# A change to a kernel

A Trainium2 kernel in raw Bass. Each change is traced through the code before it is run; then its result is given, and at the end why.

## The inputs

From the reference program:

~~~python
kernel_name = 'mk_gps_d2_gnn_r8_309ef2'
~~~

The reference program's inputs, by name, type and shape:

~~~text
x: float32 [1250, 1024]
src: int32 [20000]
dst: int32 [20000]
edge_type_2: int32 [20000]
L0_gnn_W: float32 [1024, 1024]
L0_gnn_b: float32 [1024]
L0_mix_W_qkv: float32 [1024, 3072]
L0_mix_gamma: float32 [1024]
L0_mix_beta: float32 [1024]
L0_mix_W_out: float32 [1024, 1024]
L0_mix_b_out: float32 [1024]
L0_ffn_w_gate: int32 [384, 1024]
L0_ffn_w_up: int32 [384, 1024]
L0_ffn_w_down: int32 [1024, 384]
L1_gnn_ln_weight: float32 [1024]
L1_gnn_W_rel: float32 [2, 1024, 286]
L1_gnn_W_root: float32 [1024, 286]
L1_gnn_conv_bias: float32 [286]
L1_gnn_wo_weight: float32 [286, 1024]
L1_mix_w_qkv: float32 [3072, 1024]
L1_mix_w_out: float32 [1024, 1024]
L1_mix_b_out: float32 [1024]
L1_ffn_Wg: float32 [1024, 8]
L1_ffn_W1: float32 [8, 1024, 256]
L1_ffn_b1: float32 [8, 256]
L1_ffn_W2: float32 [8, 256, 1024]
L1_ffn_b2: float32 [8, 1024]
~~~

## The kernel

This version passes the check below. Parts that the changes do not touch are left out, as marked.

~~~python
from contextlib import ExitStack
import numpy as np
import concourse.bass as bass
from concourse import mybir
F32 = mybir.dt.float32
F16 = mybir.dt.float16
I16 = mybir.dt.int16
I32 = mybir.dt.int32
U32 = mybir.dt.uint32
ALU = mybir.AluOpType
ACT = mybir.ActivationFunctionType
AX = mybir.AxisListType
NODES, DIM, EDGES = 1250, 1024, 20000
TN, NT = 128, 10
# ... lines 15 to 37 left out
OUTS_AT = [5 * u // 2 + 1 for u in range(4 * NT)]
# ... lines 39 to 42 left out
SLOTS = [("mix0_qkv", 3 * PAIRS // 2), ("gnn0", 4), ("mix0_out", 4), ("ffn_up", 3), ("ffn_down", 1),
         ("gnn1", 3), ("gnn1_out", 1), ("mix1_qkv", PAIRS), ("mix1_out", 4)]
ATT = 6 + 6 * NT
TILES = [("mix0", PAIRS * ATT + PAIRS // 2 * NT), ("gnn0", 4 * NT), ("mix0_out", 4 * NT), ("agg0", 2 * NT), ("ffn_up", 18),
# ... lines 47 to 49 left out
TURNS = [("ln0", NT), ("lnO", NT), ("agg0", 2 * NT), ("ln1", NT), ("ln2", NT), ("gnn1", NT), ("tO", NT), ("ln3", NT)]
# ... lines 51 to 56 left out
SLOT0, TILE0, TURN0 = firsts(SLOTS), firsts(TILES), firsts(TURNS)
# ... lines 58 to 77 left out
def build_program(nc, A, out):
    with ExitStack() as ctx:
# ... lines 80 to 186 left out
        iota_q, before, ones_h, iota_t, ids_h = (c16[:, 0:128], c16[:, 128:256], c16[:, 256:384], c16[:, 384:412],
                                                 c16[:, 412:432])
# ... lines 189 to 423 left out
        def g_unit(pe, u):
            T = TILE0["gnn0"] + u
            wait_ring(pe, T)
            unit(pe, SLOT0["gnn0"] + u // NT, u, ps[0:TN, T % 4, 0:256], XTh, XTl, u % NT)
# ... lines 428 to 437 left out
        def out_loop(eng, stage, tile_stage, body):
            n0, T0 = SLOT0[stage], TILE0[tile_stage]
# ... lines 440 to 455 left out
        def v0_pe_one(pe, d, T, i):
            n = SLOT0["mix0_qkv"] + 3 * d
# ... lines 458 to 474 left out
        def weights_high(act, n):
            act.wait_ge(slot_begun, n)
            act.wait_ge(w_loaded, 16 * n + 16)
            w = wst[:, 0:2048]
            nc.scalar.activation(wh[n % 2][:, 0:2048], w, ACT.Copy, scale=WS).then_inc(w_high, 1)
            act.wait_ge(w_high, 2 * n - 3)
            nc.scalar.activation(w, w, ACT.Copy, scale=WS).then_inc(w_high, 1)
        def v0_act(act, d, T):
            if d >= 2:
                act.wait_ge(p_used, (d - 1) * 120)
            for i in range(NT):
                v0_act_one(act, d, T, i)
                if i == 1:
                    weights_high(act, 3 * d + 1)
# ... lines 489 to 496 left out
        def qk0_pe(pe, p, T):
            n = SLOT0["mix0_qkv"] + 3 * (p // 2) + 1 + p % 2
# ... lines 499 to 509 left out
        def qk0_act(act, p, T):
            for j in range(2):
                for c, (off, w) in enumerate(CH):
# ... lines 513 to 516 left out
                    if t == 1:
                        weights_high(act, 3 * (p // 2) + 2 + p % 2)
# ... lines 519 to 532 left out
        def attn_tile(p):
            return TILE0["mix0"] + NT + 12 + 66 * p + NT * ((p + 1) // 2) if p < PAIRS - 1 else TILE0["gnn0"] - 60
# ... lines 535 to 687 left out
        def _(pe):
# ... lines 689 to 715 left out
            for st in range(NST):
                s, b = st // 2 % 3, st % 3
                if st >= 3:
                    pe.wait_ge(rows_out, st - 2)
                for q in range(2):
                    pe.wait_ge(oh_ready, st * 2 + q + 1)
                    at = st % 2 * 2 + q
# ... lines 723 to 726 left out
                if st in OUTS_AT:
                    u = OUTS_AT.index(st)
                    if u >= 2:
                        pe.wait_ge(evac, T0 + u - 1)
                    unit(pe, SLOT0["mix0_out"] + u // NT, u, out_bank(u), OT0h, OT0l, u % NT)
# ... lines 732 to 757 left out
            def ffn_up(u, h):
                i, c = UP[u]
                n, (off, w) = SLOT0["ffn_up"] + i, CH[c]
# ... lines 761 to 789 left out
            n0, T0, r0 = SLOT0["gnn1"], TILE0["gnn1"], TURN0["ln2"]
            def down(i):
                n = SLOT0["ffn_down"]
# ... lines 793 to 833 left out
            n = SLOT0["gnn1_out"]
            gemm_nodes(pe, n, TILE0["gnn1_out"], TILE0["gnn1_out"], n % 2, yTh, yTl, 3, 512, 2)
            T0 = TILE0["mix1"]
            def qkv1(p, T, b, s):
                pe.wait_ge(w_split, p + (SLOT0["mix1_qkv"] + 1))
# ... lines 839 to 864 left out
            n0, r0, r3 = SLOT0["mix1_out"], TURN0["tO"], TURN0["ln3"]
# ... lines 866 to 936 left out
            def up(t, e):
                pe.wait_ge(blk_loaded[min(t, NE - 1)], 16)
                pe.wait_ge(xt_hi, t + 1)
                pe.wait_ge(xt_lo, t + 1)
                if t >= 1:
                    pe.wait_ge(u_hi, t)
                    pe.wait_ge(u_lo, t)
                def w(at):
                    return WB[:, bass.ds(e, 1), at:at + HE].rearrange("p a n -> p (a n)")
                o, x = ps[:, 0, 0:HE], xT[t % 2]
                nc.tensor.matmul(o, pick_e[:, 0, t:t + 1].to_broadcast([128, 128]), b1s, start=True, stop=False)
                for k in range(KD):
                    nc.tensor.matmul(o, x[:, 0, k], w(k * HE), start=False, stop=False)
                    nc.tensor.matmul(o, x[:, 0, k], w(2048 + k * HE), start=False, stop=False)
                    m = nc.tensor.matmul(o, x[:, 1, k], w(k * HE), start=False, stop=(k == KD - 1))
                m.then_inc(u_done, 1)
            def hidden_turn(t):
                pe.wait_ge(u_hi, t + 1)
                pe.wait_ge(u_lo, t + 1)
                if t >= 1:
                    pe.wait_ge(ht_hi, t)
                    pe.wait_ge(ht_lo, t)
                for b in range(2):
                    for k in range(2):
                        m = nc.tensor.transpose(psh16[:, (2 * b + k) * 128:(2 * b + k + 1) * 128],
                                                hr[t % 2][:, b, k * 128:(k + 1) * 128], ident_h)
                m.then_inc(ht_done, 1)
            def down(t, e, c):
                pe.wait_ge(ht_hi, t + 1)
                pe.wait_ge(ht_lo, t + 1)
                if t >= 1:
                    pe.wait_ge(y_out[c], t)
                def w(at):
                    return WB[:, bass.ds(e, 1), at:at + 512].rearrange("p a n -> p (a n)")
                o, h = ps[:, 2 + c, :], hT[t % 2]
                nc.tensor.matmul(o, pick_e[:, 1, t:t + 1].to_broadcast([128, 128]), b2s[:, c * 512:(c + 1) * 512],
                                 start=True, stop=False)
                for k in range(2):
                    hi, lo = 4096 + k * DIM + c * 512, 6144 + k * DIM + c * 512
                    nc.tensor.matmul(o, h[:, 0, k], w(hi), start=False, stop=False)
                    nc.tensor.matmul(o, h[:, 0, k], w(lo), start=False, stop=False)
                    m = nc.tensor.matmul(o, h[:, 1, k], w(hi), start=False, stop=(k == 1))
                m.then_inc(y_made, 1)
            pe.wait_ge(blk_ready, 1)
            pe.wait_ge(b2_split, 1)
            e, e1 = block_of(0), block_of(1)
            rows_turn(0)
            up(0, e)
            rows_turn(1)
            hidden_turn(0)
            for t in range(MT):
                if t + 2 < MT:
                    rows_turn(t + 2)
                if t + 1 < MT:
                    up(t + 1, e1)
                down(t, e, 0)
                e2 = block_of(t + 2) if t + 2 < MT else None
                if t + 1 < MT:
                    hidden_turn(t + 1)
                down(t, e, 1)
                e, e1 = e1, e2
        @block.scalar
        def _(act):
            T0 = TILE0["mix0"]
            for i in range(2):
                norm_one(act, "ln0", i)
            for i in range(NT + 3):
                if i < NT:
                    copy_one(act, "ln0", i, XTh, XS)
                    if i + 2 < NT:
                        norm_one(act, "ln0", i + 2)
                if i >= 3:
                    v0_act_one(act, 0, T0, i - 3)
            qk0_act(act, 0, T0 + NT)
            mix0(act, v0_act, qk0_act, attn_act)
            r0 = TURN0["lnO"]
            def norm(i):
                norm_one(act, "lnO", i, O0, z_normed)
            def g_high(u):
                act.wait_ge(evac, TILE0["gnn0"] + u + 1)
                if u >= 4:
                    act.wait_ge(g_saved[u % 4], 16 * (u // 4))
# ... lines 1019 to 1024 stand in the diff
                act.wait_ge(turn_done, r0 + i + 1)
# ... lines 1026 to 1031 stand in the diff
                act.wait_ge(oh_used, st * 2 + 2)
# ... lines 1033 to 1038 stand in the diff
                    i = j * 2 + s
                    act.wait_ge(t_ready, i + 1)
                    act.wait_ge(mm_done, i * 2 + (T0 - 2))
                    nc.scalar.activation(ATh[s], t32, ACT.Copy).then_inc(at_hi, 1)
            act.wait_ge(bc_saved, 48)
            for i in range(2):
                norm_one(act, "ln1", i, to=z1)
            for i in range(4):
                copy_one(act, "ln1", i, XTh, XS)
                norm_one(act, "ln1", i + 2, to=z1)
            for u in range(9):
                T = TILE0["ffn_up"] + 2 * u
                w = CH[UP[u][1]][1]
                act.wait_ge(mm_done, T + 1)
                if u >= 2:
                    act.wait_ge(h_done, u - 1)
                nc.scalar.activation(sg[u % 2][:, 0:w], ps[:, T % 4, 0:w], ACT.Silu,
                                     scale=1.0 / (127.0 * XS)).then_inc(sg_ready, 1)
                if u < 3:
                    for i in (4 + 2 * u, 5 + 2 * u):
                        copy_one(act, "ln1", i, XTh, XS)
                        if i + 2 < NT:
                            norm_one(act, "ln1", i + 2, to=z1)
            for i in range(NT):
                if i >= 2:
                    copy_one(act, "ln2", i - 2, XTh, XS)
                    act.wait_ge(zx_added, i - 1)
                norm_one(act, "ln2", i)
                act.wait_ge(z_ready, Z0["ln2"] + i + 1)
                nc.scalar.activation(bcast[0], z[i % 2][:, 0:DIM], ACT.Square,
                                     accum_out=ssq[:, i:i + 1]).then_inc(sq_done, 1)
            for i in (NT - 2, NT - 1):
                copy_one(act, "ln2", i, XTh, XS)
            T0 = TILE0["gnn1"] + NT
            for r in range(NREL):
                for i in range(NT):
                    T = T0 + r * NT + i
                    act.wait_ge(mm_done, T + 1)
                    act.wait_ge(h_done, 9)
                    if r + i == 0:
                        act.wait_ge(rn_ready, 1)
                    nc.scalar.activation(Hh[r][:, i, 0:FF], ps[0:TN, T % 4, 0:FF], ACT.Copy,
                                         scale=rn[:, 1, i:i + 1]).then_inc(h_hi, 1)
            with act.Fori(0, NT // 2) as q:
                for r in range(NREL):
                    act.wait_ge(c_loaded[r], q * 16 + 16)
                    act.wait_ge(mm_done, q * 4 + (TILE0["gnn1"] + 3 * NT + 2 * r - 2))
                    nc.scalar.activation(Bh[r], Bi[r], ACT.Copy).then_inc(c_hi, 1)
            act.wait_ge(y_min, 1)
            nc.scalar.activation(ye, ye, ACT.Exp).then_inc(y_exp, 1)
            r0 = TURN0["gnn1"]
            for i in range(NT):
                act.wait_ge(turn_done, r0 + i + 1)
                nc.scalar.activation(yTh[:, :, i * TN:(i + 1) * TN], turn_view(i % 2, 3), ACT.Copy,
                                     scale=YS).then_inc(turn_hi, 1)
            def soft(T, b, E, s, view):
                e = s
                act.wait_ge(mm_done, T + 1)
                if not isinstance(E, int) or E >= 2:
                    act.wait_ge(k_done, E - 1)
                nc.scalar.activation(view(er[e]), view(ps[:, b % 4, :]), ACT.Relu,
                                     scale=1.0 / (XS * WS)).then_inc(e_relu, 1)
                act.wait_ge(evac, T + 1)
                nc.scalar.activation(view(er[2 + e]), view(er[2 + e]), ACT.Exp).then_inc(e_exp, 1)
            pairs1(act, lambda p, T, b, s: soft_tiles(soft, p, T, b, s), lambda p, T, b, s: None)
            act.wait_ge(evac, TILE0["mix1_out"])
            for i in range(NT):
                copy_one(act, "tO", i, XTh, OS1)
            act.wait_ge(b2_split, 1)
            def copy3(i):
                act.wait_ge(turn_done, TURN0["ln3"] + i + 1)
                if i >= 3:
                    act.wait_ge(gate_done, i - 2)
                nc.scalar.activation(XM[i % 3][0].rearrange("p (b k) n -> p b k n", b=2), turn_view(i % 2), ACT.Copy,
                                     scale=XS).then_inc(turn_hi, 1)
            for i in range(NT):
                if i >= 2:
                    copy3(i - 2)
                    act.wait_ge(xr_ready, i - 1)
                norm_one(act, "ln3", i)
# ... lines 1119 to 1162 left out
        def _(pool):
# ... lines 1164 to 1188 left out
            def split_begin(n, width, scale):
                if not isinstance(n, int) or n >= 2:
                    pool.wait_ge(slot_begun, n)
                if scale == 1.0:
                    pool.wait_ge(w_float, n - SLOT0["ffn_up"] + 1)
                else:
                    pool.wait_ge(w_loaded, 16 * n + 16)
            def split_gain(width):
                w = wst[:, 0:width].rearrange("p (k n) -> p k n", k=KD)
                ch.link(g.tensor_tensor(w, w, lnw[:, :].unsqueeze(2).to_broadcast([128, KD, FF]), ALU.mult))
            def split_scale(width):
                w = wst[:, 0:width]
                ch.link(g.tensor_tensor(w, w, units[:, 2:3].to_broadcast([128, width]), ALU.mult))
            def split_high(s, width):
                ch.link(g.tensor_tensor(wh[s][:, 0:width], wst[:, 0:width],
                                        units[:, 3:4].to_broadcast([128, width]), ALU.mult))
            def split_low(s, width):
                g.tensor_tensor(wl[s][:, 0:width], wst[:, 0:width], wh[s][:, 0:width], ALU.subtract).then_inc(w_split, 1)
            def split(n, s, width, scale=WS):
                split_begin(n, width, scale)
                if width == KD * FF:
                    split_gain(width)
                if scale != 1.0:
                    split_scale(width)
                split_high(s, width)
                split_low(s, width)
            def split_loop(n0, count, width):
                with pool.Fori(0, count // 2) as j:
                    ch.enter(j, 4)
                    for s in range(2):
                        split(j * 2 + (n0 + s), (n0 + s) % 2, width)
                ch.leave(count // 2)
            def norm_pool(stage):
                for i in range(NT):
                    norm_scale(pool, ch, stage, i)
            def add_bias(n, bias):
                pool.wait_ge(b_loaded, 16 * n)
                for i in range(NT):
                    g.tensor_tensor(X[:, i], X[:, i], bias, ALU.add).then_inc(x_biased, 1)
            for i in range(NT):
                norm_scale(pool, ch, "ln0", i)
                if i == 1:
                    split_begin(0, 2048, WS)
                    split_scale(2048)
                if i == 2:
                    split_high(0, 2048)
                if i == 4:
                    split_low(0, 2048)
            def piece(p):
                s = p % 2
                pool.wait_ge(pw_loaded[s], 16 * (p // 2) + 16)
                ch.link(g.tensor_tensor(pst[s], pst[s], units[:, 2:3].to_broadcast([128, PIECE]), ALU.mult))
                if p >= 2:
                    pool.wait_ge(pw_saved[s], 32 * (p // 2))
                ch.link(g.tensor_tensor(psh[s], pst[s], units[:, 3:4].to_broadcast([128, PIECE]), ALU.mult))
                g.tensor_tensor(psl[s], pst[s], psh[s], ALU.subtract).then_inc(pw_split, 1)
            split(1, 1, 2048)
            def low_part(n):
                pool.wait_ge(w_high, 2 * n - 2)
                split_low(n % 2, 2048)
            for n in range(2, 12):
                low_part(n)
                if n == 2:
                    for k in pieces_of(1):
                        piece(k)
                    pool.wait_ge(e_pos, 1)
                    pool.wait_ge(e_clear, 16)
                for t in range((n - 2) * ET // 10, (n - 1) * ET // 10):
                    g.indirect_dma_start(edges_d, bass.IndirectOffsetOnAxis(pos[:, t:t + 1], 0),
                                         rec[:, t, :], None).then_inc(e_moved, 16)
                if n in AFTER_SLOT:
                    for k in pieces_of(AFTER_SLOT[n]):
                        piece(k)
            low_part(12)
            for k in pieces_of(PAIRS - 1):
                piece(k)
            pool.wait_ge(b_loaded, 32)
            def scale(i):
                norm_scale(pool, ch, "lnO", i)
            def gain(i):
                v = z[i % 2][:, 0:DIM]
                pool.wait_ge(z_normed, i + 1)
                g.tensor_tensor(v, v, bcast[0], ALU.mult).then_inc(z_gained, 1)
            scale(0)
            scale(1)
            gain(0)
            pool.wait_ge(fold_out, NGR)
# ... lines 1276 to 1293 stand in the diff
                pool.wait_ge(at_hi, i + 1)
                g.tensor_tensor(ATl[i % 2], t32, ATh[i % 2], ALU.subtract).then_inc(at_lo, 1)
                pool.wait_ge(b_loaded, 48)
                pool.wait_ge(xr_loaded[i], 32)
                pool.wait_ge(evac, TILE0["agg0"])
                g.tensor_tensor(X[:, i], X[:, i], bias_o, ALU.add).then_inc(x_biased, 1)
                if i >= 1:
                    norm_scale(pool, ch, "ln1", i - 1)
                if i == 3:
                    split_begin(20, 2048, 1.0)
                    split_high(0, 2048)
                if i == 4:
                    split_low(0, 2048)
                if i == 6:
                    pool.wait_ge(w_float, 2)
                    split_high(1, 2048)
                if i == 7:
                    split_low(1, 2048)
            norm_scale(pool, ch, "ln1", NT - 1)
            split(22, 0, 2048, scale=1.0)
            split(23, 1, 3072, scale=1.0)
            def residual(i):
                pool.wait_ge(z_ready, Z0["ln2"] + i + 1)
                g.tensor_tensor(X[:, i], X[:, i], z[i % 2][:, 0:DIM], ALU.add).then_inc(zx_added, 1)
            pool.wait_ge(lnw_loaded, 16)
            for i in range(NT + 1):
                if i < NT:
                    norm_scale(pool, ch, "ln2", i)
                if i == 0:
                    split_begin(24, KD * FF, WS)
                if i == 1:
                    split_gain(KD * FF)
                if i == 3:
                    split_scale(KD * FF)
                if i == 5:
                    split_high(0, KD * FF)
                if i == 7:
                    split_low(0, KD * FF)
                if i >= 1:
                    residual(i - 1)
            pool.wait_ge(ms_ready, 1)
            g.tensor_tensor(ssq[:, :], ssq[:, :], halves[:, :], ALU.pow).then_inc(ms_root, 1)
            split(25, 1, KD * FF)
            split(26, 0, KD * FF)
            split(27, 1, 3072)
            split_loop(28, 8, 3072)
            split(36, 0, 2048)
            add_bias(4, bcast[1])
            for n in (37, 38, 39):
                split(n, n % 2, 2048)
            for i in range(NT):
                norm_scale(pool, ch, "ln3", i)
            out2 = out.rearrange("n (c d) -> (n c) d", c=2)
            def gather(t):
                if t >= NG:
                    pool.wait_ge(xt_done, t - NG + 1)
                g.indirect_dma_start(xg[t % NG].rearrange("p b n -> p (b n)"), None, rows_d,
                                     bass.IndirectOffsetOnAxis(idx[:, t:t + 1], 0)).then_inc(xg_loaded[t % NG], 16)
            def add_rows(t, c):
                pool.wait_ge(y_out[c], t + 1)
                if t >= 1:
                    pool.wait_ge(summed[c], 16 * t)
                g.indirect_dma_start(out2, bass.IndirectOffsetOnAxis(idx2[:, c, t:t + 1], 0),
                                     yo[t % 3][:, c * 512:(c + 1) * 512], None,
                                     compute_op=ALU.add).then_inc(summed[c], 16)
            pool.wait_ge(idx_ready, 1)
            for s in range(2):
                pool.wait_ge(xr_saved[s], 16 * (NT // 2))
            for t in range(NG - 1):
                gather(t)
            pool.wait_ge(sc_ready, 1)
            pool.wait_ge(stored, 16 * NT)
            for t in range(MT):
                if t + NG - 1 < MT:
                    gather(t + NG - 1)
                for c in range(2):
                    add_rows(t, c)
        @block.sync
        def _(sp):
            for j, n in enumerate(("src", "dst", "edge_type_2")):
# ... lines 1374 to 1404 left out
            def load_slot(n):
                if n < SLOT0["gnn0"]:
                    load(sp, n, wst[:, 0:2048], A["w_mix0"][n])
                else:
                    load(sp, n, wst[:, 0:2048], A["w_gnn0"][n - SLOT0["gnn0"]])
# ... lines 1410 to 1448 left out
            for n in (17, 18, 19):
                load(sp, n, wst[:, 0:2048], A["w_out0"][n - SLOT0["mix0_out"]])
            load(sp, SLOT0["ffn_up"], wsti[:, 0:2048], A["w_up0"][0])
# ... lines 1452 to 1459 left out
            for n in (21, 22):
                load(sp, n, wsti[:, 0:2048], A["w_up0"][n - SLOT0["ffn_up"]])
            load(sp, SLOT0["ffn_down"], wsti, A["w_down0"][0])
            load(sp, SLOT0["gnn1"], wst[:, 0:KD * FF], A["w_gnn1"][0])
            sp.wait_ge(mm_done, TILE0["gnn1"])
            sp.dma_start(cbias, A["L1_gnn_conv_bias"].unsqueeze(0).to_broadcast([TN, FF])).then_inc(l_loaded, 16)
            for n in (25, 26):
                load(sp, n, wst[:, 0:KD * FF], A["w_gnn1"][n - SLOT0["gnn1"]])
            sp.wait_ge(w_split, SLOT0["gnn1_out"])
# ... lines 1469 to 1477 left out
            with sp.Fori(0, PAIRS) as i:
                load(sp, i + SLOT0["mix1_qkv"], wst, one(A["w_mix1"][bass.ds(i, 1)]))
            load(sp, SLOT0["mix1_out"], wst[:, 0:2048], A["w_out1"][0])
            sp.wait_ge(evac, TILE0["mix1_out"])
            sp.dma_start(bcast[1], A["L1_mix_b_out"].unsqueeze(0).to_broadcast([TN, DIM])).then_inc(b_loaded, 16)
            for n in (37, 38, 39):
                load(sp, n, wst[:, 0:2048], A["w_out1"][n - SLOT0["mix1_out"]])
# ... lines 1485 to 1513 left out
        def _(dve):
# ... lines 1515 to 1604 left out
            T0 = TILE0["gnn0"]
# ... lines 1606 to 1647 left out
            def add_rows(st):
                off = dve.value_load(st_offi[0:1, st:st + 1], min_val=0, max_val=(NBK - 1) * HP)
                dve.wait_ge(rows_out, st + 1)
                if st >= 1:
                    dve.wait_ge(b_free, st)
                rows = flat[:, bass.ds(off, BW)]
                v.tensor_tensor(rows, rows, rw[st % 4], ALU.add).then_inc(b_free, 1)
# ... lines 1655 to 1660 left out
            for st in range(NST):
                if st % 2 == 0 and st // 2 + 2 < NST // 2:
                    hot(st // 2 + 2)
                if st in OUTS_AT:
                    u = OUTS_AT.index(st)
# ... lines 1666 to 1670 left out
                add_rows(st)
# ... lines 1672 to 2109 left out
~~~

## The check

Each version is built for the chip and then run in the instruction-level simulator with its race detector on. The run must end, and the outputs must be finite and agree with the reference within bounds. A version can fail by a data race, a semaphore race, a deadlock, NaN or inf, wrong values, a read of memory that it has not written, or a refusal by the build. The simulator fills memory that was never written with NaN and refuses most reads of bytes that still belong to an earlier tile.

## Change 1, to the kernel above

~~~diff
--- before.py
+++ after.py
@@ -1019,6 +1019,7 @@
                 nc.scalar.activation(gstage[u % 4][:, 0], gtmp[u % 2], ACT.Copy, scale=GS).then_inc(g_hi, 1)
             for i in range(2):
                 norm(i)
+            weights_high(act, 13)
             for i in range(NT):
                 for u in range(4 * i, 4 * i + 4):
                     g_high(u)
@@ -1026,6 +1027,8 @@
                 nc.scalar.activation(nodes_of(OT0h, i), turn_view(i % 2), ACT.Copy, scale=OS0).then_inc(turn_hi, 1)
                 if i + 2 < NT:
                     norm(i + 2)
+                if i in (2, 5, 7):
+                    weights_high(act, 14 + i // 3)
             for r in range(4):
                 act.wait_ge(g_saved[r], 16 * NT)
             for st in range(NST):
@@ -1033,6 +1036,8 @@
                 if st >= 4:
                     act.wait_ge(b_free, st - 3)
                 nc.scalar.activation(rw[st % 4], pb[st % 3][0:TN, 0:BW], ACT.Copy).then_inc(rows_out, 1)
+                if st - 1 in (OUTS_AT[0], OUTS_AT[NT], OUTS_AT[2 * NT]):
+                    weights_high(act, 17 + OUTS_AT.index(st - 1) // NT)
             T0, r0 = TILE0["agg0"], TURN0["agg0"]
             with act.Fori(0, NT // 2) as j:
                 for s in range(2):
@@ -1276,18 +1281,17 @@
             g.iota(iota_n, pattern=[[1, BW]], base=0, channel_multiplier=0,
                    allow_small_or_imprecise_dtypes=True).then_inc(iota_ready, 1)
             gain(1)
+            low_part(13)
             for i in range(2, NT):
-                if i % 2 == 0:
-                    n = SLOT0["gnn0"] + i // 2
-                    split(n, n % 2, 2048)
                 scale(i)
                 gain(i)
+                if i in (4, 7, 9):
+                    low_part(13 + i // 3)
             pool.wait_ge(mm_done, TILE0["mix0_out"])
             pool.wait_ge(z_ready, Z0["lnO"] + NT)
             g.memset(Bc[:, NT:NB].rearrange("p a b -> p (a b)").bitcast(F32), 0.0).then_inc(bc_clear, 1)
-            split(17, 1, 2048)
-            for n in (18, 19):
-                split(n, n % 2, 2048)
+            for n in (17, 18, 19):
+                low_part(n)
             pool.wait_ge(deg_ready, 1)
             g.tensor_tensor(deg[:, 0], deg[:, 0], halves[:, :], ALU.pow).then_inc(dis_ready, 1)
             for i in range(NT):
~~~

### Trace

1. The diff, hunk by hunk.
- ACT, after `norm(0)`, `norm(1)`: `weights_high(act, 13)`. It touches `wst`, `wh[1]` and `w_high`, and waits on `slot_begun` and `w_loaded`.
- ACT, loop over i: `weights_high(act, 14 + i // 3)` at i = 2, 5, 7.
- ACT, loop over st: `weights_high(act, 17 + OUTS_AT.index(st - 1) // NT)` after the `rows_out` activation.
- Pool: `low_part(13)` after `gain(1)`. The four `split` calls at even i go, and `low_part(13 + i // 3)` comes at i = 4, 7, 9.
- Pool: `split(17)`, `split(18)`, `split(19)` become `low_part`.

2. Slot numbers. `low_part(12)` and the sync loop `for n in (17, 18, 19)` with `SLOT0["mix0_out"]` fit PAIRS = 8: qkv has slots 0..11, gnn0 12..15, mix0_out 16..19 and ffn_up starts at 20. The old pool calls at i = 2, 4, 6, 8 gave n = 13, 14, 15, 16. The new ACT calls give 13, then 14+0 = 14, 14+1 = 15, 14+2 = 16. The pool gives 13, then 13+1 = 14, 13+2 = 15, 13+3 = 16. `OUTS_AT` is 5u//2+1, so its entries 0, 10, 20 are 1, 26, 51. ACT acts at st = 2, 27, 52 with 17+0, 17+1, 17+2. Each n from 13 to 19 appears once on each engine, in order.

3. Count of `w_high`. In the passing code, ACT handles n = 2 (p = 0), 3 (p = 1), 4 (d = 1) and onward to 12 (p = 7: 3*3+2+1). Each n adds 2. After the first activation of n the count is 2(n-2)+1 = 2n-3, which is the wait inside the function. After the second it is 2n-2, which is the wait in `low_part`. For n = 13 these are 23 and 24, for n = 19 they are 35 and 36. No number is skipped, so the counts agree. Only ACT increments in the printed lines, and it does so in order.

4. Does ACT overwrite `wh[n % 2]` while PE reads it for slot n-2? `act.wait_ge(slot_begun, n)` is the same wait that `split_begin` used on the pool. `wst` is guarded by `w_loaded >= 16*n+16`. Pool's earlier read of `wh[n % 2]` in `split_low` for n-2 incremented `w_split`, which PE must see before that slot, hence before `slot_begun` reaches n. Closed, with the increment line of `slot_begun` left out but its meaning unchanged.

5. Is the read-write order on `wst` sound? The first activation reads `wst` into `wh`; the second scales it in place after waiting 2n-3, so the first has completed. Pool then waits 2n-2 before `split_low` reads both and writes `wl[n % 2]`. The Trainium skill (PSUM page) says that a semaphore update attached to an engine instruction fires on its completion, and these are attached. `wl` is free for the same reason as `wh`, through ACT's `slot_begun` wait. Closed.

6. Are the values the same? The old path multiplied `wst` by `units[:, 2:3]`, then by `units[:, 3:4]` into `wh`, then subtracted. The new one makes `wh` as Copy with scale WS and `wst` as Copy with scale WS, then subtracts. Slots 2 to 12 already take this route, with the same width 2048 and f32 `wst`. The scale for 13..19 was the default WS, the same. The split stays a high and a low part of WS times the weight.

7. Deadlock at slot 13. ACT waits `slot_begun >= 13`, that is PE begun slot 12 with g unit 0. That needs `w_split` 13, which `low_part(12)` gives before the pool's lnO work. ACT has already issued `norm(0)` and `norm(1)`, so the pool can run `gain(0)` and `gain(1)` and reach `low_part(13)`. The load of 13 was formerly needed before `scale(2)`, when ACT might already have done `g_high(0..3)`; now it must come before `g_high(0)`. Whether the sync queue puts a wait on a g save in front of that load lies in lines 1410 to 1448, which are left out. Nothing printed shows such a wait. This stays a small open risk.

8. Slots 14 to 16.
- n = 14: ACT at i = 2 has run `g_high(11)`, so u = 10 (slot 13) has begun and `slot_begun` is 14. `norm(4)` comes before the call, so the pool's `gain(4)` ends and `low_part(14)` is reached. Slot 14 is first used at u = 20, which ACT needs at i = 5.
- n = 15: at i = 5, u = 20..23 are evacuated, so slot 14 has begun. `norm(7)` precedes the call, pool runs `gain(7)`, then `low_part(15)`. First use is u = 30, needed at ACT's i = 7.
- n = 16: at i = 7, u = 31 is evacuated, `norm(9)` has run, and pool's `gain(9)` leads to `low_part(16)`.
Does ACT ever wait for a scale behind a blocked `low_part`? `norm(5)` at i = 3 needs `scale(5)`, behind `low_part(14)`, whose halves ACT made at the end of i = 2. `norm(8)` at i = 6 needs `scale(8)`, behind `low_part(15)`, made at the end of i = 5. No cycle. These loads are needed no earlier in ACT's progress than before: old split(14) sat before `scale(4)`, which ACT needed at i = 2.

9. Slots 17 to 19.
- st = 2: ACT waits `oh_used >= 6`, so PE is past st = 1, where u = 0 began slot 16. That needed `low_part(16)`, made in step 8. `slot_begun` is 17.
- st = 27: `oh_used >= 56` puts PE past st = 26, where u = 10 began slot 17, made ready by ACT at st = 2. Then st = 52 follows from u = 20 at st = 51 in the same way.
- Slot 19 is used at u = 30, st = 76, well after st = 52.
While ACT sits in the call, PE's direct wait on ACT in this loop is `rows_out >= st - 2`. At st = 27 ACT has already incremented to 28, so PE can go to st = 30 and is past 26.
The printed sync loads for 17..19 are consecutive and wait for nothing visible of a later st. The old load(19) already held that queue until about st = 26, so later per-st work on that queue would have stalled there too.

10. What else sat behind the removed splits? `bc_clear` still precedes 17. `dis_ready` follows `low_part(19)`, which ends after ACT's st = 52, where it formerly followed PE's st = 51. The printed DVE `add_rows` waits only on `rows_out` and `b_free`, so nothing printed needs `dis_ready` inside the loop. The removed `ch.link` calls concern only the pool's own chain; `low_part` makes none, as in the loop for n = 2..11. `scale` and `gain` keep their own waits.

11. Next writer: `split_begin(20, 2048, 1.0)` waits `slot_begun >= 20`, then writes `wh[0]`, last written by ACT for 18 and read by PE in slot 18. `slot_begun` 20 means slot 19 has begun. Closed. No new operand breaks an engine rule: ACT reads and writes SBUF only.

12. Weighing. Counts, guards and values match, and the progress of ACT, pool and PE shows no cycle. The riskiest new access is ACT's write of `wh[1]` and `wst` for slot 13, closed by `act.wait_ge(slot_begun, n)` and the `w_loaded` wait, with the unseen position of load 13 on the sync queue as the remaining doubt. The forecast is a pass.

Verdict before the run: it passes the check (chance of passing: 86 in 100).

### Result

The version passed the check. It also gave the right result on a Trainium2 chip.

## Why change 1 passed

A near version deadlocked:

~~~text
DeadlockException: Deadlock detected!
simulate(): machine quiescent with 19 timeline(s) still parked — deadlock:
  core 0 I-22282: parked on SemWait { wait: SyncWait { sync_type: semaphore, id: 110, ant_name: Some("st_ready"), wait_mode: sem_ge_imm, wait_value: Some(15), wait_reg: None }, receive_overhead_ns: 8 }
  core 0 I-24965: parked on SemWait { wait: SyncWait { sync_type: semaphore, id: 104, ant_name: Some("w_high"), wait_mode: sem_ge_imm, wait_value: Some(26), wait_reg: None }, receive_overhead_ns: 35 }
[cut]
~~~

From that version to this one:

~~~diff
--- before.py
+++ after.py
@@ -1018,7 +1018,7 @@
                     act.wait_ge(g_saved[u % 4], 16 * (u // 4))
                 nc.scalar.activation(gstage[u % 4][:, 0], gtmp[u % 2], ACT.Copy, scale=GS).then_inc(g_hi, 1)
-            weights_high(act, 13)
             for i in range(2):
                 norm(i)
+            weights_high(act, 13)
             for i in range(NT):
                 for u in range(4 * i, 4 * i + 4):
@@ -1282,9 +1282,10 @@
                    allow_small_or_imprecise_dtypes=True).then_inc(iota_ready, 1)
             gain(1)
+            low_part(13)
             for i in range(2, NT):
-                if i % 2 == 0:
-                    low_part(SLOT0["gnn0"] + i // 2)
                 scale(i)
                 gain(i)
+                if i in (4, 7, 9):
+                    low_part(13 + i // 3)
             pool.wait_ge(mm_done, TILE0["mix0_out"])
             pool.wait_ge(z_ready, Z0["lnO"] + NT)
~~~

The weakest point is the crossed order of two in-order programs. ACT makes the high half of slot n. Pool's `low_part(n)` waits for `w_high` at 2n-2, and Pool also produces the scales that ACT's `norm` calls depend on.

In the near version, Pool at i = 4 called `low_part(14)` ahead of `scale(4)`. The message's wait of 26 fits 2·14-2. ACT's own waits are 2n-3, which are odd, so 26 is Pool's. ACT calls `weights_high(act, 14 + i // 3)` at i = 2 only after `norm(i + 2)`, that is `norm(4)`. That needs `scale(4)`, behind Pool's blocked wait. The `st_ready` wait of 15 is likely this same `norm(4)`: ten for ln0, then the fifth of lnO. The message names no engine, and the line that holds that wait is not printed.

In this version `if i in (4, 7, 9): low_part(13 + i // 3)` stands after `gain(i)`. `scale(4)` and `gain(4)` are therefore issued before the wait, and ACT reaches `weights_high` for 14. The same holds for 7 with slot 15 and 9 with slot 16.

The rule comes from the code: a wait must not precede work its producer needs. The simulator and chip runs both passed. The near version on a chip is not run.

The trace in hindsight. The forecast was right. Step 8 decided it: "Does ACT ever wait for a scale behind a blocked `low_part`?" It places `norm(4)` before the slot 14 call, `gain(4)` before `low_part(14)`, and repeats this for 7 and 9. The recounts hold: `w_high` 23/24 and 35/36, `OUTS_AT` 1, 26, 51, and `oh_used` 6 and 56. Step 7 rested on the left-out sync lines, step 4 on the left-out `slot_begun` increment, and step 9 guessed when the old load(19) held its queue. The pass shows no deadlock from the placement of those loads; it does not reveal the lines.

To carry over. When part of a producer's work moves to another engine, check for each slot that the consumer's new wait comes after every result the producer needs before it reaches that slot, here `scale(i)` before `low_part`.
